# Earlier scheduling of the side projections (Q, K, V tiles) inside the attention chunk loop, across TensorE, ScalarE, VectorE and GpSimd

A Trainium2 kernel in raw Bass, reviewed for correctness before it was run.

## The reference

~~~python
import numpy as np
import jax
import jax.numpy as jnp
def _softmax(x, axis=-1):
    return jax.nn.softmax(x, axis=axis)
def _gelu(x):
    return jax.nn.gelu(x, approximate=True)
def _silu(x):
    return jax.nn.silu(x)
def _sigmoid(x):
    return jax.nn.sigmoid(x)
def _layernorm(x, axis=-1, eps=1e-05):
    m = jnp.mean(x, axis=axis, keepdims=True)
    v = jnp.var(x, axis=axis, keepdims=True)
    return (x - m) / jnp.sqrt(v + eps)
def _scatter_add(tgt, idx, src, axis=0):
    return tgt.at[idx].add(src)
def _segment_sum(src, seg, n):
    return jax.ops.segment_sum(src, seg, n)
kernel_name = 'mk_seq_preln_d1_jaxref_r8_99ad74'
def setup_inputs(seed: int=0):
    np.random.seed(seed)
    _w = jnp.asarray
    def _L0_attn_setup():
        import jax, jax.numpy as jnp
        import numpy as np
        import math
        HIDDEN = 512
        NUM_HEADS = 32
        HEAD_DIM = HIDDEN // NUM_HEADS
        SCALE = 1.0 / HEAD_DIM
        def _alibi_slopes(n_heads: int) -> np.ndarray:
            cp2 = 2 ** math.floor(math.log2(n_heads))
            base = 2 ** (-2 ** (-(math.log2(cp2) - 3)))
            slopes = base ** np.arange(1, cp2 + 1, dtype=np.float32)
            if cp2 != n_heads:
                extra_base = 2 ** (-2 ** (-(math.log2(2 * cp2) - 3)))
                n_rem = min(cp2, n_heads - cp2)
                extra = extra_base ** np.arange(1, 1 + 2 * n_rem, 2, dtype=np.float32)
                slopes = np.concatenate([slopes, extra])
            return slopes.astype(np.float32)
        key = jax.random.key(seed)
        k1, k2, k3, k4, k5 = jax.random.split(key, 5)
        B, S = (2, 256)
        return {'hidden_states': jax.random.normal(k1, (B, S, HIDDEN), dtype=jnp.float32), 'w_attn': jax.random.normal(k2, (HIDDEN, 3 * HIDDEN), dtype=jnp.float32) * 0.02, 'b_attn': jnp.zeros((3 * HIDDEN,), dtype=jnp.float32), 'w_proj': jax.random.normal(k3, (HIDDEN, HIDDEN), dtype=jnp.float32) * 0.02, 'b_proj': jnp.zeros((HIDDEN,), dtype=jnp.float32)}
    _L0_attn_in = _L0_attn_setup()
    def _L0_ffn_setup():
        import jax, jax.numpy as jnp
        import numpy as np
        HIDDEN = 512
        INTER = 1376
        key = jax.random.key(seed)
        k0, k1, k2, k3 = jax.random.split(key, 4)
        scale_h = 1.0 / np.sqrt(HIDDEN)
        scale_i = 1.0 / np.sqrt(INTER)
        return {'x': jax.random.normal(k0, (4, 32, HIDDEN), dtype=jnp.float32), 'w_gate': jax.random.normal(k1, (INTER, HIDDEN), dtype=jnp.float32) * scale_h, 'w_up': jax.random.normal(k2, (INTER, HIDDEN), dtype=jnp.float32) * scale_h, 'w_down': jax.random.normal(k3, (HIDDEN, INTER), dtype=jnp.float32) * scale_i}
    _L0_ffn_in = _L0_ffn_setup()
    _d = {'L0_attn_hidden_states': _L0_attn_in['hidden_states'], 'L0_attn_w_attn': _L0_attn_in['w_attn'], 'L0_attn_b_attn': _L0_attn_in['b_attn'], 'L0_attn_w_proj': _L0_attn_in['w_proj'], 'L0_attn_b_proj': _L0_attn_in['b_proj'], 'L0_ffn_w_gate': _L0_ffn_in['w_gate'], 'L0_ffn_w_up': _L0_ffn_in['w_up'], 'L0_ffn_w_down': _L0_ffn_in['w_down']}
    _x0 = _d['L0_attn_hidden_states']
    _d['L0_attn_hidden_states'] = jax.random.normal(jax.random.fold_in(jax.random.key(seed), 1), (4, 512, 512), dtype=_x0.dtype)
    del _x0
    return _d
def reference(L0_attn_hidden_states, L0_attn_w_attn, L0_attn_b_attn, L0_attn_w_proj, L0_attn_b_proj, L0_ffn_w_gate, L0_ffn_w_up, L0_ffn_w_down):
    def _L0_attn_ref(hidden_states, w_attn, b_attn, w_proj, b_proj):
        import jax, jax.numpy as jnp
        import numpy as np
        import math
        HIDDEN = 512
        NUM_HEADS = 32
        HEAD_DIM = HIDDEN // NUM_HEADS
        SCALE = 1.0 / HEAD_DIM
        def _alibi_slopes(n_heads: int) -> np.ndarray:
            cp2 = 2 ** math.floor(math.log2(n_heads))
            base = 2 ** (-2 ** (-(math.log2(cp2) - 3)))
            slopes = base ** np.arange(1, cp2 + 1, dtype=np.float32)
            if cp2 != n_heads:
                extra_base = 2 ** (-2 ** (-(math.log2(2 * cp2) - 3)))
                n_rem = min(cp2, n_heads - cp2)
                extra = extra_base ** np.arange(1, 1 + 2 * n_rem, 2, dtype=np.float32)
                slopes = np.concatenate([slopes, extra])
            return slopes.astype(np.float32)
        B, S, _ = hidden_states.shape
        H, D = (NUM_HEADS, HEAD_DIM)
        qkv = hidden_states @ w_attn + b_attn
        q, k, v = jnp.split(qkv, 3, axis=-1)
        q = q.reshape(B, S, H, D)
        k = k.reshape(B, S, H, D)
        v = v.reshape(B, S, H, D)
        scores = jnp.einsum('bqhd,bkhd->bhqk', q, k) * SCALE
        slopes = jnp.asarray(_alibi_slopes(H))
        pos = jnp.arange(S)
        rel = pos[None, :] - pos[:, None]
        bias = slopes[:, None, None] * rel[None, :, :]
        causal = rel <= 0
        scores = jnp.where(causal[None, None], scores + bias[None], -jnp.inf)
        attn = jax.nn.softmax(scores, axis=-1)
        out = jnp.einsum('bhqk,bkhd->bqhd', attn, v).reshape(B, S, HIDDEN)
        return out @ w_proj + b_proj
    def _L0_ffn_ref(x, w_gate, w_up, w_down):
        import jax, jax.numpy as jnp
        import numpy as np
        HIDDEN = 512
        INTER = 1376
        gate = jax.nn.silu(jnp.einsum('bsh,ih->bsi', x, w_gate))
        up = jnp.einsum('bsh,ih->bsi', x, w_up)
        return jnp.einsum('bsi,hi->bsh', gate * up, w_down)
    x = L0_attn_hidden_states
    x = x + _L0_attn_ref(_layernorm(x, axis=-1), L0_attn_w_attn, L0_attn_b_attn, L0_attn_w_proj, L0_attn_b_proj)
    x = x + _L0_ffn_ref(_layernorm(x, axis=-1), L0_ffn_w_gate, L0_ffn_w_up, L0_ffn_w_down)
    return x
_drawn_inputs = setup_inputs
def setup_inputs(seed=0):
    import zlib
    import numpy as np
    out = dict(_drawn_inputs(seed))
    spreads = {'L0_attn_b_attn': (0.0, 0.1), 'L0_attn_b_proj': (0.0, 0.1)}
    factors = {}
    for name, (base, spread) in spreads.items():
        noise = np.random.default_rng([zlib.crc32(name.encode()), seed]).standard_normal(out[name].shape)
        drawn = base * np.exp(spread * noise) if base else spread * noise
        out[name] = jnp.asarray(drawn.astype(out[name].dtype))
    for name, factor in factors.items():
        out[name] = (out[name] * factor).astype(out[name].dtype)
    return out
~~~

## The kernel before

This version passed the check below.

Parts that the change does not touch are left out, as marked.

~~~python
from contextlib import ExitStack
import numpy as np
import concourse.bass as bass
from concourse import mybir
F32 = mybir.dt.float32
F32R = mybir.dt.float32r
BF16 = mybir.dt.bfloat16
ACT = mybir.ActivationFunctionType
ALU = mybir.AluOpType
AX = mybir.AxisListType
P = 128
B, S, D = 4, 512, 512
H, HD = 32, 16
F = 1376
KT = D // P
TT = S // P
HG = P // HD
G = H // HG
NQ = H // 4
QG = NQ // G
SLOTS = 4
FT = (F + P - 1) // P
EPS = 1e-5
NEG = -1e30
Q_TERM = (0, 1, 2, 0, 1, 0)
K_TERM = (0, 0, 0, 1, 1, 2)
TERMS = len(Q_TERM)
ROW_X = TERMS * HD
K_MAX = ROW_X + 1
K_SUM = ROW_X + 5
FINE = 32
N_FINE = S // FINE - 1
K_EXP = K_SUM + N_FINE
T_TILES, S_TILES = ((0,), (1, 3), (2,)), ((3,), (2,), (0, 1))
WIDE = (512, 512, 256)
COL0 = (0, 512, 1024)
NBLK = sum(WIDE) // P
PT_RING = 6
VH = HD + 1
HEADS, CHUNKS, GROUPS = B * H, B * NQ, B * G
AHEAD = 8
CB = CHUNKS // B
EARLY = 4
AHEAD_TILES = EARLY - 1
MADE = ((("V", 2, 0), ("V", 3, 0)), (("Q", 3, 0), ("K", 3, 0)), (("P", 0, -1), ("P", 1, -1)), (("P", 2, -1), ("P", 3, -1)),
        (("Q", 0, 1), ("K", 0, 1)), (("Q", 1, 1), ("K", 1, 1)), (("V", 0, 1), ("V", 1, 1)), (("Q", 2, 1), ("K", 2, 1)))
MADE_BANK = ((5, 7), (5, 7), (7, 5), (5, 7), (5, 7), (5, 7), (5, 7), (5, 7))
TOKENS_AT = {2: ((0, 5), (1, 5)), 3: ((2, 7), (3, 7))}
def made(c):
    return [(kind, c // CB + off, i) for kind, i, off in MADE[c % CB] if 0 <= c // CB + off < B]
def tile_sequence():
    seq = [(("T", 0, k), (0, 1, 2, 7)[k]) for k in range(KT)]
    seq += [(("Q", 0, 0), 5), (("K", 0, 0), 7), (("V", 0, 0), 3), (("V", 0, 1), 4), (("Q", 0, 1), 5), (("K", 0, 1), 7),
            (("Q", 0, 2), 5), (("K", 0, 2), 7)]
    for c in range(CHUNKS):
        if c // CB + 1 <= B:
            seq += [(("T", c // CB + 1, k), bank) for k, bank in TOKENS_AT.get(c % CB, ())]
        tiles = made(c)
        if tiles:
            seq += list(zip(tiles, MADE_BANK[c % CB]))
    return seq + [(("P", B - 1, t), (0, 1, 2, 7)[t]) for t in range(TT)]
SEQ = tile_sequence()
TILE_AT = {tile: n for n, (tile, _) in enumerate(SEQ)}
BY_ACT = "TQKV"
BY_DVE = "TQKP"
def act_reads(*tile):
    return sum(kind in BY_ACT for (kind, _, _), _ in SEQ[:TILE_AT[tile] + 1])
def dve_reads(*tile):
    return sum(kind in BY_DVE for (kind, _, _), _ in SEQ[:TILE_AT[tile] + 1])
def tiles_done(*tile):
    return TILE_AT[tile] + 1
def before_in_bank(*tile):
    n = TILE_AT[tile]
    earlier = [t for t, bank in SEQ[:n] if bank == SEQ[n][1]]
    return earlier[-1] if earlier else None
def tile_bank(*tile):
    return SEQ[TILE_AT[tile]][1]
def group_made(b, g):
    return [t for t, _ in SEQ if t[0] == "K"].index(("K", b, g))
def masked_by_tensor(h):
    return h < AHEAD or not made(h // 4 - AHEAD // 4)
def slopes():
    start = 2.0 ** (-(2.0 ** -(np.log2(H) - 3)))
    return (start ** np.arange(1, H + 1, dtype=np.float32)).astype(np.float32)
def bf16_part(x):
    return (x.view(np.uint32) & np.uint32(0xFFFF0000)).view(np.float32)
def extra_rows():
    s, parts = slopes() * np.float32(HD), []
    for _ in range(3):
        p = bf16_part(s)
        parts.append(np.repeat(p[:, None], S, 1))
        s = s - p
    pos = np.arange(S, dtype=np.float32) - S // 2
    one = np.ones(S, np.float32)
    of = np.arange(S)[None, :] // FINE
    step = np.arange(1, N_FINE + 1)[:, None]
    later = (of == step).astype(np.float32)
    before = np.where(of < step, np.float32(NEG), np.float32(0.0))
    return np.concatenate(parts), np.concatenate([np.stack([pos, one, pos, one, pos]), later, before])
def rounds(b, per, k=0):
    return (b + 1) * per + k
def wait_apart(eng, apart, semaphore, value):
    eng.wait_ge(semaphore, value)
    eng.sem_inc(apart, 1)
def statistics(dve, src, stats, t):
    return dve.bn_stats(stats[:, t, :], src[:, t, :])
def moments(dve, stats, mv, moments_ready):
    for t in range(TT):
        last = dve.bn_aggr(mv[:, t, :], stats[:, t, :])
    last.then_inc(moments_ready, 1)
def normalise(dve, src, dst, mv, rstd, moments_ready, rstd_ready, count):
    dve.wait_ge(moments_ready, count)
    dve.wait_ge(rstd_ready, count)
    for t in range(TT):
        last = dve.tensor_scalar(dst[:, t, :], src[:, t, :], mv[:, t, 0:1], rstd[:, t:t + 1], ALU.subtract, ALU.mult)
    return last
def inverse_deviation(pool, mv, rstd, minus_half, moments_ready, var_ready, rstd_ready, count):
# ... lines 118 to 129 left out
def kernel_body(nc, x_d, wqkv_d, bqkv_d, wproj_d, bproj_d, wgu_d, wd_d, qx_d, kx_d, out_d):
    with ExitStack() as whole:
        bank = [whole.enter_context(nc.psum_tensor(f"bank{i}", [P, 512], F32)) for i in range(8)]
        ident = whole.enter_context(nc.sbuf_tensor("ident", [P, P], F32))
        minus_half = whole.enter_context(nc.sbuf_tensor("minus_half", [P, TT], F32))
        fT_hi = whole.enter_context(nc.sbuf_tensor("fT_hi", [P, KT, S], F32R))
        fT_lo = whole.enter_context(nc.sbuf_tensor("fT_lo", [P, KT, S], F32R))
        xt = whole.enter_context(nc.sbuf_tensor("xt", [P, TT, D], F32))
        wgu_early = [xt[:, 2 * i:2 * i + 2, :].rearrange("p c (k m) -> p c k m", k=KT) for i in range(2)]
        w_hi = whole.enter_context(nc.sbuf_tensor("w_hi", [P, KT * 3 * D], F32R))
        w_lo = whole.enter_context(nc.sbuf_tensor("w_lo", [P, KT * 3 * D], F32R))
# ... lines 141 to 143 left out
        early_in = [whole.enter_context(nc.semaphore(f"early_in{i}")) for i in range(2)]
        x1_stored = [whole.enter_context(nc.semaphore(f"x1_stored{i}")) for i in range(2)]
        half_made = whole.enter_context(nc.semaphore("half_made"))
        tokens_dram = nc.dram_tensor("tokens_dram", [B, TT, P, D], F32, kind="Internal").ap()
# ... lines 148 to 151 left out
def attention(nc, x_d, wqkv_d, bqkv_d, wproj_d, bproj_d, qx_d, kx_d, tokens_dram, bank, ident, minus_half, fT_hi, fT_lo,
              xt, wgu_d, wgu_early, early_in, x1_stored, half_made, w_hi, w_lo, wgu_e_hi, wgu_e_lo, gu_hi, gu_lo):
    x_v = x_d.rearrange("b (t p) d -> b t p d", p=P)
    stack_dram = nc.dram_tensor("stack_dram", [2, GROUPS, TERMS, P, S], BF16, kind="Internal").ap()
    slopes_dram = nc.dram_tensor("slopes_dram", [3, H, S], BF16, kind="Internal").ap()
    k_rows_dram = nc.dram_tensor("k_rows_dram", [K_EXP - ROW_X, S], BF16, kind="Internal").ap()
    q_rows_dram = nc.dram_tensor("q_rows_dram", [N_FINE, S], BF16, kind="Internal").ap()
    inv_dram = nc.dram_tensor("inv_dram", [GROUPS, HG, S], F32, kind="Internal").ap()
    pv_dram = nc.dram_tensor("pv_dram", [GROUPS, QG * P, S], F32, kind="Internal").ap()
    with ExitStack() as ctx:
        def sb(name, shape, dt=F32):
            return ctx.enter_context(nc.sbuf_tensor(name, shape, dt))
        def sem(name):
            return ctx.enter_context(nc.semaphore(name))
# ... lines 166 to 268 left out
        GATE_BANK = (3, 5)
        block = ctx.enter_context(nc.Block())
        QU = 3 * 4
        STACK_INCS = 3 * 16
        HALVES = 2
        HS = S // HALVES
        PARTS_INCS = 3 * 16
        LAST = GROUPS - 1
        def sums_of(c):
            return c // 2 - 1 if c % 2 == 0 and c >= 2 else None
        def loaded_at(c):
            at = {1: (-1, 3), 3: (0, 0), 5: (0, 1), 7: (0, 2)}.get(c % CB)
            return group_of(c, at)
        def divided_at(c):
            at = {1: (-1, 3), 4: (0, 0), 6: (0, 1), 7: (0, 2)}.get(c % CB)
            return group_of(c, at)
        def late(c):
            return c % CB in (1, 7)
        def divides(c, i):
            half = i - (2 if late(c) else 1)
            return (divided_at(c), half) if divided_at(c) is not None and half in range(HALVES) else None
        def highs(c, i):
            if i == 0 and late(c - 1) and c > 0 and divided_at(c - 1) is not None:
                return divided_at(c - 1), 1
            half = i - (3 if late(c) else 2)
            return (divided_at(c), half) if c < CHUNKS and divided_at(c) is not None and half in range(HALVES) else None
        def lows(c, i):
            if c > 0 and divided_at(c - 1) is not None and i < 2:
                if late(c - 1):
                    return [(divided_at(c - 1), i)]
                if (c - 1) % CB == 4 and i == 0:
                    return [(divided_at(c - 1), 1)]
            if i == 3 and c < CHUNKS and divided_at(c) is not None and not late(c):
                return [(divided_at(c), half) for half in range(1 if c % CB == 4 else HALVES)]
            return []
        def group_of(c, at):
            if at is None or c // CB + at[0] < 0:
                return None
            return (c // CB + at[0]) * G + at[1]
        def tokens_at(c, i):
            b = c // CB + 1
            if c % CB in TOKENS_AT and i < 2 and b <= B:
                return b, TOKENS_AT[c % CB][i][0]
            return None
        def statistics_at(c):
            if c == 0:
                return 1
            return c // CB + 2 if c % CB == 5 and c // CB + 2 <= B else None
        def normalised_at(c):
            if c == 1:
                return 1
            return c // CB + 1 if c % CB == 0 and c // CB >= 1 else None
        @block.sync
        def _(sp):
# ... lines 323 to 412 left out
            for c in range(CHUNKS):
                b, cb = c // CB, c % CB
                if c + 3 < CHUNKS and cb != 5:
                    load_stacks(c + 3)
                if cb == 3 and b > 0:
                    load_residual(b - 1, 2)
                    store_tokens(b - 1, 1)
                if cb in (1, 3, 7) and loaded_at(c) is not None:
                    load_group(loaded_at(c))
                for kind, mb, i in made(c - 1)[1:]:
                    if kind == "K":
                        store_parts("K", mb, i)
                if c + 3 < CHUNKS and cb == 5:
                    load_stacks(c + 3)
                if c > 0:
                    store_pv(c - 1)
                if sums_of(c) is not None:
                    load_row_sums(sums_of(c))
                if cb == 3 and b > 0:
# ... lines 432 to 453 left out
                if cb == 5:
                    load_group(loaded_at(c))
                if sums_of(c) is not None:
                    store_inverses(sums_of(c))
                for kind, mb, i in made(c)[:1]:
                    if kind == "Q":
                        store_parts("Q", mb, i)
# ... lines 461 to 473 left out
        def _(pool):
# ... lines 475 to 484 left out
            def reciprocal_deviation(b):
                inverse_deviation(pool, mv, rstd, minus_half, moments_ready, var_ready, rstd_ready, b + 1)
            def third_part(kind, b, g):
                c, n = "QK".index(kind), group_made(b, g)
                pool.wait_ge(p2_done, 2 * n + c + 1)
                pool.tensor_tensor(part[:, c, 2, :], rest[:, :], part[:, c, 1, :], ALU.subtract).then_inc(p3_done, 1)
            def clear_future(h):
                head = pt[:, h % PT_RING, :]
                pool.wait_ge(exp_done, 3 * h + 2)
                blocks = head[:, 0:2 * S].rearrange("p (t q) -> p t q", t=2)[:, :, 0:P]
                pool.affine_select(out=blocks, in_=blocks, compare_op=ALU.is_ge, fill=0.0, base=0,
                                   pattern=[[0, 2], [1, P]], channel_multiplier=-1).then_inc(masked, 1)
                pool.wait_ge(exp_done, 3 * h + 3)
                blocks = head[:, 2 * S - P:2 * S + P].rearrange("p (t q) -> p t q", t=2)
                pool.affine_select(out=blocks, in_=blocks, compare_op=ALU.is_ge, fill=0.0, base=0,
                                   pattern=[[0, 2], [1, P]], channel_multiplier=-1).then_inc(masked, 1)
            def add_bias(b, t):
                pool.wait_ge(xr_in[t % 2], 16 * (2 * b + t // 2 + 1))
                pool.tensor_tensor(xr(b, t), xr(b, t), bproj[:, :], ALU.add).then_inc(xr_biased, 1)
            reciprocal_deviation(0)
            pool.wait_ge(normed, 1)
            for k in range(2):
                pool.wait_ge(w_hi_done, k + 1)
                pool.tensor_tensor(wqkv_lo[:, k, 0:2 * D], wqkv_raw[:, k, 0:2 * D], wqkv_hi[:, k, 0:2 * D].bitcast(F32),
                                   ALU.subtract).then_inc(w_split, 1)
            third_part("Q", 0, 0)
            third_part("K", 0, 0)
            pool.wait_ge(bproj_in, 16)
            third_part("Q", 0, 1)
            third_part("K", 0, 1)
            third_part("Q", 0, 2)
            for c in range(CHUNKS):
                b, cb = c // CB, c % CB
                for i in range(4):
                    if i == 0:
                        for kind, mb, g in made(c - 1)[1:]:
                            if kind == "K":
                                third_part(kind, mb, g)
                    clear_future(4 * c + i)
                    if i == 3:
                        for kind, mb, g in made(c)[:1]:
                            if kind == "Q":
                                third_part(kind, mb, g)
                    if i == 3 and statistics_at(c) is not None:
                        reciprocal_deviation(statistics_at(c))
                    if b > 0 and cb == 1 and i in (0, 2):
                        add_bias(b - 1, i // 2)
                    if b > 0 and (cb, i) == (3, 3):
                        add_bias(b - 1, 2)
                    if b > 0 and (cb, i) == (4, 0):
                        add_bias(b - 1, 3)
                    if c == CHUNKS - 1 and i < 2:
                        add_bias(B - 1, i)
            add_bias(B - 1, 2)
            add_bias(B - 1, 3)
        @block.scalar
        def _(act):
            def first_weights_hi(k):
                act.wait_ge(wqk_in[k], 16)
                act.copy(wqkv_hi[:, k, 0:2 * D], wqkv_raw[:, k, 0:2 * D]).then_inc(w_hi_done, 1)
            for k in range(KT - 1):
                first_weights_hi(k)
            def transposed_hi(b, k):
                act.wait_ge(tile_done, tiles_done("T", b, k))
                act.copy(fT_hi[:, k, :], bank[tile_bank("T", b, k)][:, :]).then_inc(act_read, 1)
            def first_part(kind, b, g):
                c, n = "QK".index(kind), group_made(b, g)
                act.wait_ge(tile_done, tiles_done(kind, b, g))
                need(act, parts_stored[c], n * PARTS_INCS)
                act.activation(part[:, c, 0, :], bank[tile_bank(kind, b, g)][:, :], ACT.Identity,
                               bias=bias_qkv[:, c * G + g:c * G + g + 1]).then_inc(act_read, 1)
            def second_part(kind, b, g):
                c = "QK".index(kind)
                act.wait_ge(dve_read, dve_reads(kind, b, g))
                act.copy(part[:, c, 1, :], rest[:, :]).then_inc(p2_done, 1)
            def copy_values(b, t):
                act.wait_ge(tile_done, tiles_done("V", b, t))
                need(act, pv_done, (b - 1) * CB)
                at = (b % 2 * TT + t) * H * VH
                act.copy(v_all[:, at:at + H * VH].rearrange("p (h e) -> p h e", e=VH)[:, :, 0:HD],
                         bank[tile_bank("V", b, t)][:, :].rearrange("p (h e) -> p h e", e=HD)).then_inc(act_read, 1)
            def read_tile(kind, b, i):
                if kind == "V":
                    copy_values(b, i)
# ... lines 569 to 596 left out
                act.wait_ge(m_copied, c + 1)
                for a in range(2):
                    row = ROW_X + 1 + 2 * a
                    act.dma_start(q_st[row:row + 1, c % SLOTS, :, :].rearrange("p h (t n) -> p (h t) n", n=P),
                                  mt[a * n:(a + 1) * n, c % 2, :]).then_inc(m_placed[c % 2], 16)
            def weight_hi(f, c):
                act.wait_ge(raw_in[f], 16)
                act.copy(wgu_e_hi[:, f, c, :, :], wgu_raw[f][:, c, :, :]).then_inc(early_hi_done, 1)
            def gate(f):
                act.wait_ge(gate_done, f + 1)
                act.wait_ge(early_lo_done, 2 * EARLY)
                need(act, gu_done, f - 1)
                act.activation(silu[:, f % 2, :], bank[GATE_BANK[f % 2]][:, :], ACT.Silu).then_inc(silu_done, 1)
            def high(f):
                act.wait_ge(gu_done, f + 1)
                act.copy(gu_hi[:, f, :], gu[:, f % 2, :]).then_inc(gu_hi_done, 1)
            for k in range(KT):
                if k == 2:
                    first_weights_hi(KT - 1)
                transposed_hi(0, k)
            act.wait_ge(wv_in, 16)
            act.copy(wqkv_hi[:, :, 2 * D:3 * D], wqkv_raw[:, :, 2 * D:3 * D]).then_inc(w_hi_done, 1)
            act.wait_ge(bias_in, 16)
            for kind in "QK":
                first_part(kind, 0, 0)
                second_part(kind, 0, 0)
            act.wait_ge(wproj_in, 16)
            act.copy(wproj_hi[:, :, :], wproj_raw[:, :, :]).then_inc(w_hi_done, 1)
            copy_values(0, 0)
            copy_values(0, 1)
            for kind in "QK":
                first_part(kind, 0, 1)
                second_part(kind, 0, 1)
            first_part("Q", 0, 2)
            place_maxima(0)
            second_part("Q", 0, 2)
            for c in range(CHUNKS):
                for i in range(4):
                    h = 4 * c + i
                    if i == 0:
                        for tile in made(c - 1)[1:]:
                            read_tile(*tile)
                    exponential(h, 0)
                    exponential(h, 1)
                    if i == 3:
                        for tile in made(c)[:1]:
                            if tile[0] == "Q":
                                second_part(*tile)
                    if i == 0:
                        for tile in made(c - 1)[1:]:
                            if tile[0] == "K":
                                second_part(*tile)
                    if i != 3 and highs(c, i) is not None:
                        attention_hi(*highs(c, i))
                    exponential(h, 2)
                    if i == 3 and highs(c, i) is not None:
                        attention_hi(*highs(c, i))
                    if tokens_at(c, i) is not None:
                        transposed_hi(*tokens_at(c, i))
                    if i == 0 and c > 0:
                        copy_pv(c - 1)
                    if i == 1 and c + 1 < CHUNKS:
                        place_maxima(c + 1)
                    if i == 2:
                        for tile in made(c)[:1]:
                            read_tile(*tile)
                    if c in (CHUNKS - 4, CHUNKS - 3):
                        weight_hi(2 * (c - CHUNKS + 4) + i // 2, i % 2)
            attention_hi(*highs(CHUNKS, 0))
            copy_pv(CHUNKS - 1)
            gate(0)
            high(0)
            for i in range(HALVES):
                attention_hi(LAST, i)
            for f in range(1, AHEAD_TILES):
                gate(f)
                high(f)
        @block.vector
        def _(dve):
            first_steps = [0]
            def first_step(ins):
                first_steps[0] += 1
                ins.then_inc(w_split_v, 1)
                dve.wait_ge(w_split_v, first_steps[0])
            steps = [0]
            def step(ins):
                steps[0] += 1
                ins.then_inc(step_done, 1)
                dve.wait_ge(step_done, steps[0])
            for t in range(TT):
                dve.wait_ge(x_in[t], 16)
                last = statistics(dve, xt, stats, t)
            first_step(last)
            moments(dve, stats, mv, moments_ready)
            dve.wait_ge(rows_in, 48)
            dve.tensor_copy(qx_sb, qx_raw).then_inc(rows_cast, 1)
            dve.tensor_copy(kx_sb, kx_raw).then_inc(rows_cast, 1)
            dve.tensor_copy(qm_sb, qm_raw).then_inc(rows_cast, 1)
            normalise(dve, xt, xt, mv, rstd, moments_ready, rstd_ready, 1).then_inc(normed, 1)
            def first_weights_lo(k):
                dve.wait_ge(w_hi_done, k + 1)
                first_step(dve.tensor_tensor(wqkv_lo[:, k, 0:2 * D], wqkv_raw[:, k, 0:2 * D],
                                             wqkv_hi[:, k, 0:2 * D].bitcast(F32), ALU.subtract))
            def transposed_lo(b, k):
                dve.wait_ge(act_read, act_reads("T", b, k))
# ... lines 702 to 710 left out
            def add_projection(b, t):
                dve.wait_ge(tile_done, tiles_done("P", b, t))
                dve.wait_ge(xr_biased, b * TT + t + 1)
                dve.tensor_tensor(xr(b, t), bank[tile_bank("P", b, t)][:, :], xr(b, t), ALU.add).then_inc(dve_read, 1)
            def read_tile(kind, b, i):
                if kind in "QK":
                    remainder(kind, b, i)
# ... lines 718 to 779 left out
                dve.wait_ge(silu_done, f + 1)
                dve.wait_ge(up_done, f + 1)
                need(dve, gu_hi_done, f - 1)
                dve.tensor_tensor(gu[:, f % 2, :], bank[GATE_BANK[f % 2] + 1][:, :], silu[:, f % 2, :],
                                  ALU.mult).then_inc(gu_done, 1)
                dve.wait_ge(gu_hi_done, f + 1)
                dve.tensor_tensor(gu_lo[:, f, :], gu[:, f % 2, :], gu_hi[:, f, :].bitcast(F32),
                                  ALU.subtract).then_inc(gu_lo_done, 1)
            for k in range(KT):
                if k % 2 == 0:
                    first_weights_lo(2 + k // 2)
                transposed_lo(0, k)
            assert first_steps[0] == qk_split_count()
            dve.wait_ge(bias_in, 16)
            dve.wait_ge(w_hi_done, KT + 1)
            first_step(dve.tensor_tensor(wqkv_lo[:, :, 2 * D:3 * D], wqkv_raw[:, :, 2 * D:3 * D],
                                         wqkv_hi[:, :, 2 * D:3 * D].bitcast(F32), ALU.subtract))
            assert first_steps[0] == v_split_count()
            remainder("Q", 0, 0)
            remainder("K", 0, 0)
            dve.wait_ge(w_hi_done, KT + 2)
            first_step(dve.tensor_tensor(wproj_lo[:, :, :], wproj_raw[:, :, :], wproj_hi[:, :, :].bitcast(F32), ALU.subtract))
            remainder("Q", 0, 1)
            remainder("K", 0, 1)
            for h in range(AHEAD):
                for k in range(3):
                    block_maxima(h, k)
                if h % 4 == 3:
                    row_maxima(h // 4)
                if h == 5:
                    remainder("Q", 0, 2)
                    copy_maxima(0)
            for c in range(CHUNKS):
                for i in range(4):
                    ahead = 4 * c + i + AHEAD
                    def scored(k):
                        if ahead < HEADS:
                            block_maxima(ahead, k)
                    scored(0)
                    if i == 3:
                        for tile in made(c)[:1]:
                            if (tile[0], tile[2]) != ("P", 2):
                                read_tile(*tile)
                    scored(1)
                    if i == 3 and sums_of(c) is not None:
                        invert_row_sums(sums_of(c))
                    if i == 1 and c + 1 < CHUNKS:
                        copy_maxima(c + 1)
                    if i == 0:
                        for tile in made(c - 1)[:1]:
                            if (tile[0], tile[2]) == ("P", 2):
                                read_tile(*tile)
                        for tile in made(c - 1)[1:]:
                            if (tile[0], tile[2]) != ("P", 3):
                                read_tile(*tile)
                    if divides(c, i) is not None and not (late(c) and i == 2):
                        divide(*divides(c, i))
                    scored(2)
                    if late(c) and i == 2 and divides(c, i) is not None:
                        divide(*divides(c, i))
                    if i == 1:
                        for kind, b, t in made(c - 1)[1:]:
                            if (kind, t) == ("P", 3):
                                add_projection(b, t)
                    for a, half in lows(c, i):
                        attention_lo(a, half)
                    if tokens_at(c, i) is not None:
                        transposed_lo(*tokens_at(c, i))
                    if i == 3 and c + 2 < CHUNKS:
                        row_maxima(c + 2)
                    if statistics_at(c) is not None:
                        for t in ((0,), (1, 2), (3,), ())[i]:
                            token_statistics(statistics_at(c), t)
                    if normalised_at(c) is not None:
                        normalise_tokens(normalised_at(c), i)
                    if c in (CHUNKS - 3, CHUNKS - 2):
                        weight_lo(2 * (c - CHUNKS + 3) + i // 2, i % 2)
            for i in range(HALVES):
                for a, half in lows(CHUNKS, i):
# ... lines 859 to 873 left out
        def _(pe):
            pe.wait_ge(masks_made, 3)
            def free(*tile):
                before = before_in_bank(*tile)
                if before is not None:
                    if before[0] in BY_ACT:
                        pe.wait_ge(act_read, act_reads(*before))
# ... lines 881 to 889 left out
            def project(kind, b, i, lo=0, hi=3 * KT):
                out = free(kind, b, i) if lo == 0 else bank[tile_bank(kind, b, i)]
                first = (kind, b, i) == ("Q", 0, 0)
                if lo == 0 and kind in "QKV" and not first:
                    pe.wait_ge(dve_read, dve_reads("T", b, KT - 1))
                if lo == 0 and (kind, b) == ("P", B - 1):
# ... lines 896 to 920 left out
                if hi == 3 * KT:
                    last.then_inc(tile_done, 1)
            def between(c, lo, hi):
                tiles = made(c)
                if c >= CHUNKS - 2:
                    k = c - (CHUNKS - 2)
# ... lines 927 to 933 left out
            def scores(h, k):
# ... lines 935 to 944 left out
                for t in S_TILES[k]:
                    n = (t + 1) * P
                    by_tensor = masked_by_tensor(h)
                    last = pe.matmul(bank[k][:, at:at + n], q_st[0:K_MAX, s, h % 4, t * P:(t + 1) * P],
                                     k_st[0:K_MAX, s, h % 4, 0:n], start=True, stop=not by_tensor)
                    if by_tensor:
                        last = pe.matmul(bank[k][:, at + n - P:at + n], identb[:, :], mask_qk[:, S - P:S],
# ... lines 952 to 973 left out
            def weigh_values(c, tiles):
                b = c // CB
                for t in tiles:
                    if t == 0:
                        pe.wait_ge(masked, 8 * c + 7)
                        pe.wait_ge(act_read, act_reads("V", b, TT - 1))
                        pe.wait_ge(m_copied, min(c + 2, CHUNKS))
                    if t == 3:
                        pe.wait_ge(masked, 8 * c + 8)
                    at = (0, 4 * P, 8 * P, 7 * P)[t]
                    n = S - t * P
                    for j in range(4):
                        v = ((b % 2 * TT + t) * H + (4 * c + j) % H) * VH
                        last = pe.matmul(bank[6][32 * j:32 * j + 32, t * P:S], v_all[:, v:v + 2 * HD],
                                         pt[:, (4 * c + j) % PT_RING, at:at + n], start=(t == 0), stop=(t == 2))
                    if t == 2:
                        last.then_inc(pv_done, 1)
            for k in range(KT):
                transpose_tokens(0, k)
            project("Q", 0, 0)
            project("K", 0, 0)
            pe.wait_ge(w_split_v, v_split_count())
            project("V", 0, 0)
            project("V", 0, 1)
            project("Q", 0, 1)
            project("K", 0, 1)
            for h in range(AHEAD):
                for k in range(3):
                    scores(h, k)
                    at = 9 * (h % 4) // 3 + k
                    project("QK"[h // 4], 0, 2, at, at + 1)
                if h == 5:
                    transpose_maxima(0)
            for c in range(CHUNKS):
                for i in range(4):
                    h = 4 * c + i
                    for k in range(3):
                        scores(h + AHEAD, k)
                        if (i, k) == (1, 1) and c + 1 < CHUNKS:
                            transpose_maxima(c + 1)
                        if (i, k) == (1, 2) and tokens_at(c, 1) is not None:
                            transpose_tokens(*tokens_at(c, 1))
                        shifted_scores(h, k)
                        if i > 0 and k < 2:
                            between(c, 8 * (i - 1) + 4 * k, 8 * (i - 1) + 4 * k + 4)
                        if (i, k) == (0, 1) and c > 0:
                            weigh_values(c - 1, (0, 1, 3, 2))
                        if (i, k) == (0, 1) and tokens_at(c, 0) is not None:
                            transpose_tokens(*tokens_at(c, 0))
            def gate_up(f):
                if f == 0:
                    pe.wait_ge(early_lo_done, 2 * EARLY)
                    pe.wait_ge(dve_read, dve_reads("T", B, KT - 1))
                    pe.wait_ge(exp_done, 3 * HEADS)
                if f == 1:
                    pe.wait_ge(dve_read, dve_reads("P", B - 2, TT - 1))
                    pe.wait_ge(pv_copied, CHUNKS)
                need(pe, gu_done, f - 1)
                for c, done in enumerate((gate_done, up_done)):
                    exact_product(pe, bank[GATE_BANK[f % 2] + c],
                                  [(wgu_e_hi[:, f, c, k, :], wgu_e_lo[:, f, c, k, :], fT_hi[:, k, :], fT_lo[:, k, :])
                                   for k in range(KT)]).then_inc(done, 1)
            def project_block(k):
                for t in range(TT):
                    project("P", B - 1, t, 3 * k, 3 * k + 3)
            weigh_values(CHUNKS - 1, (0, 1, 3, 2))
            gate_up(0)
            project_block(2)
            gate_up(1)
            gate_up(2)
            project_block(3)
            pe.wait_ge(gu_done, AHEAD_TILES)
            f = AHEAD_TILES
            exact_product(pe, bank[4], [(wgu_e_hi[:, f, 0, k, :], wgu_e_lo[:, f, 0, k, :], fT_hi[:, k, :], fT_lo[:, k, :])
                                        for k in range(KT)]).then_inc(half_made, 1)
def qk_split_count():
    return 1 + KT - 2
def v_split_count():
    return qk_split_count() + 1
def exact_product(pe, out, operands, start=True, stop=True):
    passes = [p for a_hi, a_lo, b_hi, b_lo in operands for p in ((a_hi, b_hi), (a_hi, b_lo), (a_lo, b_hi))]
    for i, (a, c) in enumerate(passes):
        last = pe.matmul(out[:, :], a, c, start=(start and i == 0), stop=(stop and i == len(passes) - 1))
    return last
def ffn(nc, tokens_dram, wgu_d, wd_d, out_d, bank, ident, minus_half, hT_hi, hT_lo, wgu_early, early_in, x1_stored,
        half_made, wgu_e_hi, wgu_e_lo, gu_hi, gu_lo, w_hi, w_lo):
    out_v = out_d.rearrange("b (t p) d -> b t p d", p=P)
    RAW, RAW_DOWN, GU, WD = 2, 3, EARLY, 4
    PLAIN = EARLY + 1
    TILES = [(0, f) for f in range(AHEAD_TILES, PLAIN)] + [(1, f) for f in range(PLAIN)]
    EVEN_TILES = PLAIN - AHEAD_TILES
    UNITS = [(0, f) for f in range(PLAIN, FT)] + [(1, f) for f in range(FT)]
    FIRST = FT - PLAIN
    DOWNS = [(0, f) for f in range(FT - 1)] + [(1, 0), (0, FT - 1)] + [(1, f) for f in range(1, FT)]
    DOWNS += [(b + 2, f) for b, f in DOWNS]
    PAIR = 2 * FT
    BEHIND = {u: EARLY + u for u in range(FIRST)} | {u: PAIR + u - FIRST - 1 for u in range(FIRST + 1, len(UNITS))}
    END = {FIRST - 1: FT, len(UNITS) - 1: PAIR + FT}
    TOKEN_STATISTICS = {(1, 0): (2, (0,)), (1, 1): (2, (1, 2)), (2, 0): (2, (3,)), (2, 1): (3, (0, 1)), (4, 1): (3, (2, 3))}
    TOKEN_NORMS = {(3, 0): (2, (0,)), (3, 1): (2, (1, 2)), (4, 0): (2, (3,)), (5, 0): (3, (0,)), (5, 1): (3, (1, 2, 3))}
    DOWN_BANK = ((0, 1, 2, 3), (5, 4, 6, 7), (4, 5, 6, 7), (2, 1, 3, 0))
    T_BANK = (4, 5, 6, 7)
# ... lines 1076 to 1084 left out
    with ExitStack() as ctx:
        def sb(name, shape, dt=F32):
            return ctx.enter_context(nc.sbuf_tensor(name, shape, dt))
        def sem(name):
            return ctx.enter_context(nc.semaphore(name))
# ... lines 1090 to 1269 left out
        def _(act):
# ... lines 1271 to 1301 left out
            def weight_sums_hi(u):
# ... lines 1303 to 1305 left out
                act.copy(place(w_hi, u)[:, S1:S4 + 1, :, :], weight_sum[:, :, :, :]).then_inc(w_hi_done, 1)
            def combination_hi(j, made):
                act.wait_ge(combined, made)
                act.copy(cT_hi[:, j, :, :], cT[j]).then_inc(c_hi, 1)
            def round_combination_hi(r):
# ... lines 1311 to 1336 left out
            tile_gate(2)
            for j, made in ((T1, 2), (T3, 3), (T2, 4)):
                combination_hi(j, made)
            tile_gate(3)
            tile_gate(4)
# ... lines 1342 to 1560 left out
        def _(pe):
# ... lines 1562 to 1622 left out
            def unit(u):
                pair, f = UNITS[u]
                n = BEHIND.get(u)
                def behind(t):
                    if n is not None:
                        down(n, t)
                if u == 0:
# ... lines 1630 to 1680 left out
def kernel(**inputs):
# ... lines 1682 to 1701 left out
    args = [nc.dram_tensor(n, a.shape, mybir.dt.from_np(a.dtype), kind="ExternalInput").ap() for n, a in arrays.items()]
    out = nc.dram_tensor("out", (B, S, D), F32, kind="ExternalOutput").ap()
# ... lines 1704 to 1706 left out
~~~

## The change

In most chunks whose side tiles are Q/K or V projections, the change starts and finishes those tiles earlier within the four-head chunk. A new predicate `early_tiles(c)` picks the chunks. For them TensorE spreads the 24 passes from (0, 0) to (3, 0). ScalarE reads the first tile at head 1 and the second at head 3, and the remainder, second part and third part of Q move up to head 2. The second tile's bank is therefore read by ScalarE in its own chunk, and such a chunk starts its projections at its first head.

~~~diff
--- before.py
+++ after.py
@@ -74,8 +74,10 @@
     earlier = [t for t, bank in SEQ[:n] if bank == SEQ[n][1]]
     return earlier[-1] if earlier else None
 def tile_bank(*tile):
     return SEQ[TILE_AT[tile]][1]
+def early_tiles(c):
+    return c % CB in (0, 1, 5, 6, 7) and c < CHUNKS - 2
 def group_made(b, g):
     return [t for t, _ in SEQ if t[0] == "K"].index(("K", b, g))
 def masked_by_tensor(h):
     return h < AHEAD or not made(h // 4 - AHEAD // 4)
@@ -520,9 +522,9 @@
                         for kind, mb, g in made(c - 1)[1:]:
                             if kind == "K":
                                 third_part(kind, mb, g)
                     clear_future(4 * c + i)
-                    if i == 3:
+                    if i == (2 if early_tiles(c) else 3):
                         for kind, mb, g in made(c)[:1]:
                             if kind == "Q":
                                 third_part(kind, mb, g)
                     if i == 3 and statistics_at(c) is not None:
@@ -632,14 +634,14 @@
             second_part("Q", 0, 2)
             for c in range(CHUNKS):
                 for i in range(4):
                     h = 4 * c + i
-                    if i == 0:
+                    if i == 0 and not early_tiles(c - 1):
                         for tile in made(c - 1)[1:]:
                             read_tile(*tile)
                     exponential(h, 0)
                     exponential(h, 1)
-                    if i == 3:
+                    if i == (2 if early_tiles(c) else 3):
                         for tile in made(c)[:1]:
                             if tile[0] == "Q":
                                 second_part(*tile)
                     if i == 0:
@@ -656,10 +658,13 @@
                     if i == 0 and c > 0:
                         copy_pv(c - 1)
                     if i == 1 and c + 1 < CHUNKS:
                         place_maxima(c + 1)
-                    if i == 2:
+                    if i == (1 if early_tiles(c) else 2):
                         for tile in made(c)[:1]:
+                            read_tile(*tile)
+                    if i == 3 and early_tiles(c):
+                        for tile in made(c)[1:]:
                             read_tile(*tile)
                     if c in (CHUNKS - 4, CHUNKS - 3):
                         weight_hi(2 * (c - CHUNKS + 4) + i // 2, i % 2)
             attention_hi(*highs(CHUNKS, 0))
@@ -815,9 +820,9 @@
                     def scored(k):
                         if ahead < HEADS:
                             block_maxima(ahead, k)
                     scored(0)
-                    if i == 3:
+                    if i == (2 if early_tiles(c) else 3):
                         for tile in made(c)[:1]:
                             if (tile[0], tile[2]) != ("P", 2):
                                 read_tile(*tile)
                     scored(1)
@@ -1013,10 +1018,14 @@
                             transpose_maxima(c + 1)
                         if (i, k) == (1, 2) and tokens_at(c, 1) is not None:
                             transpose_tokens(*tokens_at(c, 1))
                         shifted_scores(h, k)
-                        if i > 0 and k < 2:
-                            between(c, 8 * (i - 1) + 4 * k, 8 * (i - 1) + 4 * k + 4)
+                        if early_tiles(c):
+                            at = {(0, 0): 0, (1, 0): 4, (1, 1): 8, (2, 0): 12, (2, 1): 16, (3, 0): 20}.get((i, k))
+                        else:
+                            at = 8 * (i - 1) + 4 * k if i > 0 and k < 2 else None
+                        if at is not None:
+                            between(c, at, at + 4)
                         if (i, k) == (0, 1) and c > 0:
                             weigh_values(c - 1, (0, 1, 3, 2))
                         if (i, k) == (0, 1) and tokens_at(c, 0) is not None:
                             transpose_tokens(*tokens_at(c, 0))
~~~

## The check

The check is the build for the chip, then a run in the instruction-level simulator with its race detector on. The run must end, and the outputs must be finite and agree with the reference within bounds. The ways it can end:

A. it passes
B. a data race: two accesses to the same memory (SBUF, PSUM or DRAM) that nothing orders, a PSUM bank conflict among them
C. a semaphore race: a wait that different increments can meet, or an increment or clear that is not ordered with a wait and can change what the wait sees
D. deadlock or hang: instructions wait on each other for ever, whether the build finds the cycle, the simulator stops, or the run times out
E. NaN or inf turns up in an output or on the way
F. wrong values: finite, but they differ from the reference by more than the check allows
G. a read of memory that was never written or still holds another tile's data, or an access out of bounds
H. the build refuses the kernel: no space, an operand or instruction that the hardware rules do not allow, or a check of the builder such as low-precision accumulation
I. the chip stops the program with an error

## The review, before the run

**PE pass coverage.** The early map `{(0, 0): 0, (1, 0): 4, (1, 1): 8, (2, 0): 12, (2, 1): 16, (3, 0): 20}` covers 0..24 once, in order. Tile 0 ends at (1, 1) and tile 1 at (3, 0). `tile_done` still follows `SEQ`. Safe.

**Banks 5 and 7.** `free` waits for the reader of the tile before in the bank. A first tile now starts at (0, 0). Its predecessor in bank 5 was read by ACT, and by DVE too unless it is a V tile, no later than the preceding chunk or the prologue. Safe.

**Q chain in an early chunk.** ACT runs `first_part` at i=1. DVE runs the remainder at i=2 after `scored(0)`. ACT runs `second_part` at i=2 after `exponential(h, 1)`. Pool runs `third_part` at i=2 after `clear_future`. PE needs none of these to pass (2, 1), so there is no cycle.

**K chain in the steady state.** ACT runs `first_part` at i=3. The remainder, `second_part` and `third_part` stay at i=0 of the next chunk. The reuse of `part` is held by `need(act, parts_stored[c], n * PARTS_INCS)`. Safe.

**V tiles.** `copy_values` needs `pv_done` at `(b - 1) * CB`, which is long past. `weigh_values` waits for `act_reads("V", b, TT - 1)`. Safe.

**Tail.** Chunks 30 and 31 are not early. Chunk 29 is early, but `made(29)` is empty because its batch would be 4. Safe.

**Order of `act_read` against `SEQ`.** The second tile of chunk 1 is read at its i=3, before the token transposes of chunk 2. Chunk 4 is not early, so its K is read at chunk 5 i=0, before chunk 5's Q at i=1. Safe.

**Entry to the loop, least trusted.** The loop uses `made(c - 1)` at c = 0 on purpose. In Python `-1 % 8` is 7 and `-1 // 8` is -1, so `made(-1)` is `[("Q",0,2), ("K",0,2)]`. The ACT prologue ends with `first_part("Q", 0, 2)`, `place_maxima(0)`, `second_part("Q", 0, 2)`. It never reads K(0,2), which PE makes in bank 7 during heads 4 to 7. The old `if i == 0:` at c = 0 did that read.

The new guard is `if i == 0 and not early_tiles(c - 1)`. `early_tiles(-1)` tests `7 in (0, 1, 5, 6, 7)` and `-1 < 30`, so it is True and the read is skipped. The replacement read, `if i == 3 and early_tiles(c)`, runs only for c from 0 and never for -1. `first_part("K", 0, 2)` is therefore never issued.

**Counts.**
- The ACT prologue adds 4 T, Q0, K0, V0, V1, Q1, K1 and Q2 to `act_read`, which makes 11. `act_reads("K", 0, 2)` is 12.
- The DVE prologue leaves `dve_read` at 9 (4 T, Q0, K0, Q1, K1, Q2). `dve_reads("K", 0, 2)` is 10.

**At c = 0, i = 0.**
- ACT runs `exponential(0, 0)` and `exponential(0, 1)`. It then reaches the unchanged `second_part("K", 0, 2)`, which waits for `dve_read` >= 10.
- DVE, after `scored(1)`, reaches the K(0,2) remainder. That body is left out, but it consumes `part[:, 1, 0, :]`, and `first_part` signals only through `act_read`. It must wait for 12 and sees 11.
- ACT cannot issue its next `act_read` increment, because it sits behind the wait for DVE. The two wait on each other for ever.
- Pool's `third_part("K", 0, 2)` starves on `p2_done`. PE stalls once DVE stops draining score banks.

Apart from the missing read, nothing before this point differs from the passing version except PE's first passes of V(0,2). Those are ordered behind the reads of Q(0,2) in bank 5, so no race should be reported first.

Only the hidden body of the remainder leaves doubt. Without an `act_read` wait it would read the first part that K(0,1) left in `part[:, 1, 0, :]`.

A 2%, B 2%, C 1%, D 92%, E 1%, F 1%, G 1%, H 0%, I 0%.

Forecast: D

## The result

The version deadlocked.

~~~text
DeadlockException: Deadlock detected!
simulate(): machine quiescent with 44 timeline(s) still parked — deadlock:
  core 0 I-120: parked on SemWait { wait: SyncWait { sync_type: semaphore, id: 137, ant_name: Some("p3_done"), wait_mode: sem_ge_imm, wait_value: Some(6), wait_reg: None }, receive_overhead_ns: 0 }
  core 0 I-1402: parked on SemWait { wait: SyncWait { sync_type: semaphore, id: 135, ant_name: Some("dve_read"), wait_mode: sem_ge_imm, wait_value: Some(10), wait_reg: None }, receive_overhead_ns: 8 }
  core 0 I-1404: parked on DeviceAcquire { device: Engine { engine: Activation, component: WAIT_STAGE }, role: OTHER, parts: DeviceParts { mask: 65535, mode: 0 } }
  core 0 I-1406: parked on DeviceAcquire { device: Engine { engine: Activation, component: WAIT_STAGE }, role: OTHER, parts: DeviceParts { mask: 65535, mode: 0 } }
  core 0 I-1408: parked on DeviceAcquire { device: Engine { engine: Activation, component: WAIT_STAGE }, role: OTHER, parts: DeviceParts { mask: 65535, mode: 0 } }
  core 0 I-1410: parked on DeviceAcquire { device: Engine { engine: Activation, component: WAIT_STAGE }, role: OTHER, parts: DeviceParts { mask: 65535, mode: 0 } }
  core 0 I-1412: parked on DeviceAcquire { device: Engine { engine: Activation, component: WAIT_STAGE }, role: OTHER, parts: DeviceParts { mask: 65535, mode: 0 } }
  core 0 I-2917: parked on SemWait { wait: SyncWait { sync_type: semaphore, id: 134, ant_name: Some("act_read"), wait_mode: sem_ge_imm, wait_value: Some(12), wait_reg: None }, receive_overhead_ns: 11 }
  core 0 I-4725: parked on DeviceAcquire { device: Engine { engine: PE, component: WAIT_STAGE }, role: OTHER, parts: DeviceParts { mask: 65535, mode: 0 } }
  core 0 I-4725: parked on SemWait { wait: SyncWait { sync_type: semaphore, id: 152, ant_name: Some("exp_done"), wait_mode: sem_ge_imm, wait_value: Some(3), wait_reg: None }, receive_overhead_ns: 29 }
  core 0 I-4726: parked on DeviceAcquire { device: Engine { engine: PE, component: WAIT_STAGE }, role: OTHER, parts: DeviceParts { mask: 65535, mode: 0 } }
  core 0 I-4727: parked on DeviceAcquire { device: Engine { engine: PE, component: WAIT_STAGE }, role: OTHER, parts: DeviceParts { mask: 65535, mode: 0 } }
  core 0 I-4728: parked on DeviceAcquire { device: Engine { engine: PE, component: WAIT_STAGE }, role: OTHER, parts: DeviceParts { mask: 65535, mode: 0 } }
  core 0 I-4729: parked on DeviceAcquire { device: Engine { engine: PE, component: WAIT_STAGE }, role: OTHER, parts: DeviceParts { mask: 65535, mode: 0 } }
[cut]
~~~

## The repair

A later version passed the same check. Against the failing version:

~~~diff
--- before.py
+++ after.py
@@ -70,19 +70,19 @@
 def tiles_done(*tile):
     return TILE_AT[tile] + 1
 def before_in_bank(*tile):
     n = TILE_AT[tile]
     earlier = [t for t, bank in SEQ[:n] if bank == SEQ[n][1]]
     return earlier[-1] if earlier else None
 def tile_bank(*tile):
     return SEQ[TILE_AT[tile]][1]
 def early_tiles(c):
-    return c % CB in (0, 1, 5, 6, 7) and c < CHUNKS - 2
+    return c % CB in (0, 1, 5, 6, 7) and 0 <= c < CHUNKS - 2
 def group_made(b, g):
     return [t for t, _ in SEQ if t[0] == "K"].index(("K", b, g))
 def masked_by_tensor(h):
     return h < AHEAD or not made(h // 4 - AHEAD // 4)
 def slopes():
     start = 2.0 ** (-(2.0 ** -(np.log2(H) - 3)))
     return (start ** np.arange(1, H + 1, dtype=np.float32)).astype(np.float32)
 def bf16_part(x):
     return (x.view(np.uint32) & np.uint32(0xFFFF0000)).view(np.float32)
~~~

## Why

**The fault.** ACT no longer reads tile K(0,2), because the new predicate answers True for chunk -1. The two lines that matter are these:

`return c % CB in (0, 1, 5, 6, 7) and c < CHUNKS - 2`

`if i == 0 and not early_tiles(c - 1):`

At c = 0 the guard asks about chunk -1. In Python `-1 % 8` is 7, and -1 is below 30, so `early_tiles(-1)` is True and the read loop is skipped.

The loop depends on that trip. `made(-1)` takes `MADE[7]` with batch `-1 // 8 + 1 = 0`, so it returns Q(0,2) and K(0,2). The ACT prologue reads Q(0,2) only and leaves K(0,2) to c = 0, i = 0. The replacement read, `if i == 3 and early_tiles(c):`, would have to run at c = -1, which is not a trip of the loop.

**The counts.** By the end of its prologue ACT has raised `act_read` for four T tiles, Q0, K0, V0, V1, Q1, K1 and Q2, which makes 11. `act_reads("K", 0, 2)` is 12. DVE has raised `dve_read` for four T tiles, Q0, K0, Q1, K1 and Q2, which makes 9. `dve_reads("K", 0, 2)` is 10.

**Code order at c = 0, i = 0.**
- ACT: `exponential(h, 0)`, `exponential(h, 1)`, then the unguarded `second_part` of K(0,2), then `exponential(h, 2)`.
- DVE: `scored(0)`, `scored(1)`, then `read_tile` for K(0,2), which calls `remainder`.

ACT stops in `second_part` on `dve_read` >= 10. The increment it needs belongs to K(0,2)'s remainder on DVE. That remainder waits for `act_read` >= 12, which only an ACT read of K(0,2) or something later on ACT could supply. Every later ACT read stands behind the wait where ACT is parked.

The message shows both sides: `dve_read` with `wait_value: Some(10)` and `act_read` with `wait_value: Some(12)`.

The other printed waits follow. `exp_done` >= 3 needs `exponential(0, 2)`, which stands after `second_part` in ACT's order, and PE is parked on it. `p3_done` >= 6 is the sixth third part, which is K(0,2)'s.

**The repair.** It changes one term: `0 <= c < CHUNKS - 2`. Now `early_tiles(-1)` is False, so ACT reads K(0,2) at c = 0, `act_read` reaches 12, and DVE and then ACT proceed. The only negative argument is `c - 1` at c = 0, so no other decision changes. The repair restores the missing read, so it cures the fault; it does not silence a check. The rest of the earlier schedule (the PE map and the moved Q steps) stayed in the version that passed.

**Not settled.** The body of `remainder` is not printed. That the wait for 12 is its wait follows from the counts and code order. Which PE line waits for `exp_done` >= 3, and which line waits for `p3_done`, are also not printed. The list of parked timelines is cut.

## On a chip

The same hang is to be expected on a chip, because the missing increment is absent from ACT's own instruction stream and no timing can supply it. This rests on the code and on the Trainium skill's page "Debugging Trainium Hangs", which lists unsatisfiable semaphore waits as a cause of kernel hangs; no chip run is shown.

## The review in hindsight

The review was right. The deciding step was to evaluate the new predicate at the one negative argument that the loop gives it: "`early_tiles(-1)` tests `7 in (0, 1, 5, 6, 7)` and `-1 < 30`, so it is True and the read is skipped." It then listed the ACT prologue's reads and found 11 against 12, and 9 against 10 for DVE. The 12 and the 10 are the values in the tool's message.

There is one small flaw. The review said "PE stalls once DVE stops draining score banks", but the first PE wait printed is on `exp_done` >= 3, which ACT raises. Placing `exponential(h, 2)` after `second_part` in ACT's order would have shown that the third exponential never comes, although the PE line that waits for it is left out. This does not touch the cycle or the letter. Its remark that Pool starves on `p2_done` is neither shown nor contradicted by the cut list.

## What to carry to other kernels

When a loop looks back with `c - 1`, evaluate every predicate at the value before the first trip. Python's `%` and `//` turn -1 into the last position of the previous period, and older code may rely on that. When a change moves a step from one trip to the trip before, check who performs it for the first trip, whose predecessor is a prologue. Recount the increments at the loop's entry against the first waits on every engine.
